# A change to a kernel

A Trainium2 kernel in raw Bass. Each change is traced through the code before it is run; then its result is given, and at the end why.

## The inputs

From the reference program:

~~~python
kernel_name = 'mk_cond_seq_d4_seqx_r4_28f910'
~~~

The reference program's inputs, by name, type and shape:

~~~text
x: float32 [64, 64, 512]
itok_B_1_2: int32 [64]
itok_B_17_1546: int32 [64]
_lenS: int32 [64]
L0_cond_W_down: float32 [3, 512, 256]
L0_cond_b_down: float32 [3, 256]
L0_cond_W_up: float32 [3, 256, 512]
L0_cond_b_up: float32 [3, 512]
L0_cond_gamma: float32 [3, 512]
L0_cond_beta: float32 [3, 512]
L1_cond_Wq: float32 [512, 512]
L1_cond_Wk: float32 [512, 512]
L1_cond_Wv: float32 [512, 512]
L1_cond_Wp: float32 [512, 512]
L1_cond_bp: float32 [512]
L1_cond_cW1: float32 [512, 2048]
L1_cond_cb1: float32 [2048]
L1_cond_cW2: float32 [2048, 512]
L1_cond_cb2: float32 [512]
L1_cond_mW1: float32 [1024, 2048]
L1_cond_mb1: float32 [2048]
L1_cond_mW2: float32 [2048, 512]
L1_cond_mb2: float32 [512]
L2_cond_W_down: float32 [3, 512, 256]
L2_cond_b_down: float32 [3, 256]
L2_cond_W_up: float32 [3, 256, 512]
L2_cond_b_up: float32 [3, 512]
L2_cond_gamma: float32 [3, 512]
L2_cond_beta: float32 [3, 512]
L3_cond_W_down: float32 [3, 512, 256]
L3_cond_b_down: float32 [3, 256]
L3_cond_W_up: float32 [3, 256, 512]
L3_cond_b_up: float32 [3, 512]
L3_cond_ln_w: float32 [3, 512]
L3_cond_ln_b: float32 [3, 512]
~~~

## The kernel

This version passes the check below. Parts that the changes do not touch are left out, as marked.

~~~python
from contextlib import ExitStack
import concourse.bass as bass
from concourse import mybir
F32 = mybir.dt.float32
F32R = mybir.dt.float32r
I32 = mybir.dt.int32
ALU = mybir.AluOpType
ACT = mybir.ActivationFunctionType
AX = mybir.AxisListType.X
P = 128
NSEQ = 64
LEN = 64
D = 512
KD = D // P
BN = 256
KB = BN // P
ROLES = 3
HID = 4 * D
CH = HID // D
GS = 8
NG = NSEQ // GS + ROLES - 1
SLOTS = NG * GS
GT = GS * LEN // P
# ... lines 24 to 26 left out
SBT = NSEQ * LEN // SB
TT = SBT // P
NH = SBT // 512
HT = TT // NH
XP = 4
# ... lines 32 to 35 left out
WROW = KD * BN + KB * D + KB
def product(pe, out, terms):
    last = None
    for i, ((lh, ll), (rh, rl)) in enumerate(terms):
        pe.matmul(out, lh, rh, start=(i == 0), stop=False)
        pe.matmul(out, lh, rl, start=False, stop=False)
        last = pe.matmul(out, ll, rh, start=False, stop=(i == len(terms) - 1))
    return last
def route(nc, consts, roles, codes, cb2):
    tab_src, tab_dst, tab_row, target_bias, ident = consts
    with ExitStack() as ctx:
        def sb(name, shape, dt=F32):
            return ctx.enter_context(nc.sbuf_tensor(name, shape, dt))
        def sem(name):
            return ctx.enter_context(nc.semaphore(name))
# ... lines 51 to 55 left out
        before = sb("before", [NSEQ, NSEQ])
# ... lines 57 to 60 left out
        place = sb("place", [NSEQ, ROLES])
# ... lines 62 to 79 left out
        ps_slot = ctx.enter_context(nc.psum_tensor("ps_slot", [P, 512], F32))
# ... lines 81 to 87 left out
        def _(sp):
            sp.dma_start(role_i[:], roles).then_inc(small_in, 16)
            sp.dma_start(codes_i[:], codes.broadcast_to([P, NSEQ])).then_inc(small_in, 16)
            sp.dma_start(cb2_sb[:], cb2).then_inc(small_in, 16)
        @block.gpsimd
        def _(pool):
            pool.memset(ident[:], 0.0).then_inc(made, 1)
# ... lines 95 to 114 left out
        def _(v):
            steps = [0]
            def step(ins):
                ins.then_inc(dve, 1)
                steps[0] += 1
                v.wait_ge(dve, steps[0])
# ... lines 121 to 131 left out
            step(v.tensor_scalar(up_r[:], up_i[:], -GS, None, ALU.bitwise_and))
            step(v.memset(base[:], 0.0))
            step(v.tensor_copy(base[:, 1:2], up_r[:, 0:1]))
            step(v.tensor_tensor(base[:, 2:3], base[:, 1:2], up_r[:, 1:2], ALU.add))
            step(v.tensor_tensor(place[:], base[:], ps_rank[:, 0:ROLES], ALU.add))
            step(v.tensor_tensor(placed[:], place[:], onehot[:], ALU.mult))
            step(v.reduce_sum(slot[:], placed[:], axis=AX))
            step(v.tensor_scalar(off_slot[:], iota_slot[:], -1.0, seq_off[:], ALU.mult, ALU.add))
            step(v.scalar_tensor_tensor(out=at_slot[:], in0=iota_slot[:], scalar=slot[:], in1=off_slot[:],
                                        op0=ALU.is_equal, op1=ALU.mult))
            step(v.tensor_copy(at_row[:], at_slot[:].rearrange("b (s a) -> b s a", a=1)
                               .broadcast_to([NSEQ, SLOTS, SROWS])))
            assert steps[0] == 19
            step(v.tensor_scalar(past1[:], iota_grp[:], base[0:1, 1:2], None, ALU.is_ge))
            step(v.tensor_scalar(past2[:], iota_grp[:], base[0:1, 2:3], None, ALU.is_ge))
            step(v.tensor_tensor(role_at[:], past1[:], past2[:], ALU.add))
            for layer in range(3):
                step(v.tensor_scalar(tab_row[:, layer * NG:(layer + 1) * NG], role_at[:],
                                     float(ROLES * layer), None, ALU.add))
            v.wait_ge(slots, 1)
            step(v.scalar_tensor_tensor(out=rows[:], in0=ps_slot[:, 0:NG], scalar=float(SROWS),
                                        in1=slot_rows[:], op0=ALU.mult, op1=ALU.add))
            step(v.tensor_copy(tab_dst[:, NG:2 * NG], rows[:]))
            for half in range(2):
                step(v.tensor_scalar(tab_src[:, half * NG:(half + 1) * NG], rows[:], float(NROWS - 1), None, ALU.min))
            step(v.tensor_copy(tab_dst[:, 0:NG], rows[:]))
        @block.tensor
        def _(pe):
            pe.wait_ge(made, 11)
            pe.wait_ge(dve, 3)
            pe.matmul(ps_rank[:, 0:ROLES], before[:], onehot[:], start=True, stop=True)
            pe.matmul(ps_rank[:, ROLES:2 * ROLES], ones[:], onehot[:], start=True, stop=True)\
                .then_inc(ranks, 1)
            pe.wait_ge(dve, 19)
            for n in range(NG):
                last = pe.matmul(ps_slot[:, n:n + 1], at_row[:, n * GS:(n + 1) * GS, :].rearrange("b s r -> b (s r)"),
                                 ones[:, 0:1], start=True, stop=True)
# ... lines 169 to 202 stand in the diff
        neg_mean = pair("neg_mean", [P, GT])
# ... lines 204 to 315 stand in the diff
                pe.wait_ge(fold_in[f], 32)
                for m in tiles:
# ... lines 318 to 543 stand in the diff
    w_raw = [w[:, 0:KD * D] for w in w_rows]
    NA, NBU, NC = 2 * CH + 1, 2 * CH + 1, CH
    TILES = KD * NH
    HTILES = 2 * CH * TILES
    with ExitStack() as ctx:
        place = [nc.sbuf_base]
        def sb(name, shape, dt=F32, at=None):
            size = 1
            for x in shape[1:]:
                size *= x
            if at is None:
                at = (place[0] + 31) // 32 * 32
                place[0] = at + 4 * size
                where[name] = at
            return nc.alloc_sbuf_tensor_at(name, shape, dt, offset=at)
        where = {}
        def sem(name):
            return ctx.enter_context(nc.semaphore(name))
        x_tok = sb("x_tok", [P, TT, D])
        base = x_tok[:].rearrange("p t n -> p (t n)")
        cms = base.rearrange("p (k n) -> p k n", k=KD)
        acc = sb("acc", [P, KD, SBT])
        xc_hi = sb("xc_hi", [P, KD, SBT], F32R)
        xc_lo = sb("xc_lo", [P, KD, SBT], F32R)
        o_hi = sb("o_hi", [P, KD, SBT], F32R, at=places["o_hi"])
        o_lo = sb("o_lo", [P, KD, SBT], F32R, at=places["o_lo"])
        h_hi = sb("h_hi", [P, KD, SBT], F32R)
        h_lo = sb("h_lo", [P, KD, SBT], F32R)
        a_hi = h_hi[:].rearrange("p k n -> p (k n)")[:, 0:KD * 512].rearrange("p (k n) -> p k n", k=KD)
        a_lo = h_lo[:].rearrange("p k n -> p (k n)")[:, 0:KD * 512].rearrange("p (k n) -> p k n", k=KD)
        yT = sb("yT", [P, KD, 512], at=where["h_hi"] + 4 * KD * 512)
        stage = sb("stage", [P, TT, D], at=where["h_lo"])
        w_hi = {s: sb(f"w_hi{s}", [P, KD, D], F32R) for s in "ABC"}
        w_lo = {s: sb(f"w_lo{s}", [P, KD, D], F32R, at=places["first_c"] if s == "C" else None) for s in "ABC"}
        g = [sb(f"g{i}", [P, 512]) for i in range(2)]
        probs = sb("probs", [P, HT, P])
        probsT = sb("probsT", [P, HT, P])
# ... lines 581 to 584 left out
        bias = sb("bias_cols", [P, 2 * HID // P + 2 * KD])
        cb1, mb1 = bias[:, 0:HID // P], bias[:, HID // P:2 * HID // P]
        bp, mb2 = bias[:, 2 * HID // P:2 * HID // P + KD], bias[:, 2 * HID // P + KD:]
        bank = [ctx.enter_context(nc.psum_tensor(f"bank{i}", [P, 512], F32)) for i in range(8)]
        x_in = [sem(f"x_in{i}") for i in range(XP)]
        bias_in = sem("bias_in")
        stored = [sem(f"stored{i}") for i in range(2)]
        hi_done = {s: sem(f"hi_done{s}") for s in "ABC"}
        lo_done = {s: sem(f"lo_done{s}") for s in "ABC"}
        tr_done = sem("tr_done")
        xraw_done = sem("xraw_done")
        xhi_done = sem("xhi_done")
        xlo_done = sem("xlo_done")
        y_mm = sem("y_mm")
        y_done = sem("y_done")
# ... lines 600 to 617 left out
        gelu_done = sem("gelu_done")
        hhi_done = sem("hhi_done")
        hlo_done = sem("hlo_done")
# ... lines 621 to 628 left out
        met = sem("met")
        def settled(eng):
            eng.sem_inc(met, 1)
# ... lines 632 to 635 left out
        def _(sp):
            def load_a(s, k, unit):
                sp.wait_ge(lo_done["A"], NA * s + k)
                sp.dma_start(w_raw[0], unit).then_inc(raw_in[0], 16)
            def load_bc(s, before_b, before_c, unit):
                sp.wait_ge(lo_done["B"], NBU * s + before_b)
                settled(sp)
                sp.wait_ge(lo_done["C"], NC * s + before_c)
                sp.dma_start(w_raw[1], unit).then_inc(raw_in[1], 16)
            def load_x(s):
                for i in range(XP):
                    sp.dma_start(x_tok[:, i * XT:(i + 1) * XT, :], src[bass.ds(s * SBT + i * XT * P, XT * P), :]
                                 .rearrange("(t p) n -> p t n", p=P)).then_inc(x_in[i], 16)
            sp.dma_start(bias[:], bias_cols).then_inc(bias_in, 16)
            load_x(0)
            for i, to in enumerate((fold_m, fold_v)):
                sp.wait_ge(raw_in[i], 16)
                sp.dma_start(to, w_raw[i]).then_inc(fold_stored, 16)
            sp.wait_ge(fold_stored, 32)
            def super_block(s, more):
# ... lines 656 to 660 left out
                for c in range(CH):
# ... lines 662 to 664 left out
                    if more and c == 0:
                        sp.wait_ge(sum_ready, TILES * s + TILES)
                        load_x(s + 1)
                for t in range(TT):
                    sp.wait_ge(fin_done, TT * s + TT + t + 1)
                    sp.dma_start(dst[bass.ds(s * SBT + t * P, P), :], stage[:, t, :]).then_inc(stored[t % 2], 16)
                for i in range(2):
                    sp.wait_ge(stored[i], 8 * TT * s + 8 * TT)
# ... lines 673 to 677 left out
        def _(pe):
# ... lines 679 to 682 left out
            def super_block(s):
                for t in range(TT):
                    if t % XT == 0:
                        pe.wait_ge(x_in[t // XT], 16 * s + 16)
                    pe.wait_ge(fin_done, TT * s + t + 1)
                    for k in range(KD):
                        last = pe.transpose(bank[t][:, k * P:(k + 1) * P], x_tok[:, t, k * P:(k + 1) * P], ident[:])
                    last.then_inc(tr_done, 1)
                def query(n):
                    pe.wait_ge(xlo_done, TT * s + HT * (n + 1))
                    for m in range(KD):
                        product(pe, bank[m][:], unit_terms("A", m, xc_hi, xc_lo, n)).then_inc(y_mm, 1)
                def scores(n):
                    pe.wait_ge(y_done, TILES * s + KD * (n + 1))
                    if n == 0:
                        pe.wait_ge(xlo_done, TT * s + HT + 1)
                    for i in range(HT):
                        t = HT * n + i
                        for k in range(KD):
                            last = pe.matmul(bank[4 + n][:, i * P:(i + 1) * P], yT[:, k, i * P:(i + 1) * P],
                                             acc[:, k, t * P:(t + 1) * P], start=(k == 0), stop=(k == KD - 1))
                    last.then_inc(s_mm, 1)
                def turn_probs(n):
                    pe.wait_ge(probs_done, 2 * NH * s + 2 * (n + 1))
                    for i in range(HT):
                        last = pe.transpose(bank[6 + n][:, i * P:(i + 1) * P], probs[:, i, :], ident[:])
                    last.then_inc(pt_mm, 1)
                def attend(n):
                    pe.wait_ge(pt_done, NH * s + n + 1)
                    for i in range(HT):
                        for k in range(KD):
                            last = pe.matmul(bank[i][:, k * P:(k + 1) * P], x_tok[:, HT * n + i, k * P:(k + 1) * P],
                                             probsT[:, i, :], start=True, stop=True)
                        last.then_inc(av_mm, 1)
# ... lines 717 to 737 left out
                def hidden(c, q, units):
                    n, j = q % NH, q // NH
                    if q >= 4:
                        pe.wait_ge(gelu_done, HTILES * s + TILES * c + q - 3)
                    product(pe, bank[q % 4][:], units(j, n)).then_inc(hid_mm, 1)
                def out_tiles(c, slot_b):
                    pe.wait_ge(lo_done["B"], slot_b)
                    for n in range(NH):
                        pe.wait_ge(hlo_done, HTILES * s + TILES * c + TILES - NH + 1 + n)
                        for m in range(KD):
# ... lines 748 to 750 left out
                            product(pe, bank[4 + r % 4][:], unit_terms("B", m, h_hi, h_lo, n)).then_inc(out_mm, 1)
# ... lines 752 to 758 left out
                with pe.Fori(0, CH) as c:
# ... lines 760 to 767 left out
                    for q in range(4):
# ... lines 769 to 771 left out
                        for i, ((lh, ll), (rh, rl)) in enumerate(unit_terms("C", j, xc_hi, xc_lo, n)):
                            pe.matmul(bank[q][:], lh, rh, start=False, stop=False)
                            pe.matmul(bank[q][:], lh, rl, start=False, stop=False)
                            last = pe.matmul(bank[q][:], ll, rh, start=False, stop=(i == KD - 1))
                        last.then_inc(hid_mm, 1)
# ... lines 777 to 780 left out
                for t in range(TT):
                    if t % HT == 0:
                        pe.wait_ge(acc_done, HTILES * (s + 1) - TILES + KD * (t // HT + 1))
                    for m in range(KD):
                        last = pe.transpose(bank[t][:, m * P:(m + 1) * P], acc[:, m, t * P:(t + 1) * P], ident[:])
                    last.then_inc(fin_mm, 1)
# ... lines 787 to 789 left out
        def _(act):
            def split(slot, n_raw, raw=None):
                i = 0 if slot == "A" else 1
                act.wait_ge(raw_in[i], 16 * n_raw)
                act.activation(w_hi[slot][:].rearrange("p k n -> p (k n)"), w_raw[i] if raw is None else raw, ACT.Copy).then_inc(hi_done[slot], 1)
            def super_block(s):
                nb = (NBU + NC) * s
                for t in range(TT):
                    act.wait_ge(tr_done, TT * s + t + 1)
                    tile = bank[t][:].rearrange("p (k t) -> p k t", k=KD)
                    act.activation(acc[:, :, t * P:(t + 1) * P], tile, ACT.Copy).then_inc(xraw_done, 1)
                    act.activation(xc_hi[:, :, t * P:(t + 1) * P], tile, ACT.Copy).then_inc(xhi_done, 1)
                def query(n):
                    for m in range(KD):
                        act.wait_ge(y_mm, TILES * s + KD * n + m + 1)
                        act.activation(yT[:, m, :], bank[m][:], ACT.Copy).then_inc(y_done, 1)
# ... lines 806 to 808 left out
                def turned(n):
# ... lines 810 to 816 left out
                def output(n):
                    for m in range(KD):
                        act.wait_ge(o_mm, TILES * s + KD * n + m + 1)
                        act.activation(o_hi[:, m, cols(n)], bank[4 + 2 * (m % 2)][:], ACT.Identity,
                                       bias=bp[:, m:m + 1]).then_inc(ohi_done, 1)
# ... lines 822 to 833 left out
                def chunk(c, bias_at):
                    for q in range(TILES):
                        n, j = q % NH, q // NH
                        at = HTILES * s + TILES * c + q + 1
# ... lines 838 to 841 left out
                        act.activation(g[q % 2][:], bank[q % 4][:], ACT.Gelu,
                                       bias=bias_at(j)).then_inc(gelu_done, 1)
# ... lines 844 to 867 left out
        def _(v):
# ... lines 869 to 873 left out
            def super_block(s):
# ... lines 875 to 878 left out
                def softmax(n):
                    v.wait_ge(s_mm, NH * s + n + 1)
                    at = NH * s + n
# ... lines 882 to 901 left out
                def attended(n):
                    for i in range(HT):
                        v.wait_ge(ahi_done, TT * s + HT * n + i + 1)
                        cs = slice(i * P, (i + 1) * P)
# ... lines 906 to 921 left out
                def hidden_lo(c):
                    for q in range(TILES):
                        n, j = q % NH, q // NH
                        v.wait_ge(hhi_done, HTILES * s + TILES * c + q + 1)
                        v.tensor_tensor(h_lo[:, j, cols(n)], g[q % 2][:], h_hi[:, j, cols(n)].bitcast(F32),
                                        ALU.subtract).then_inc(hlo_done, 1)
# ... lines 928 to 968 left out
        def _(pool):
# ... lines 970 to 985 left out
def build(nc, x, roles, codes, cb2, wqT, wkT, wvT, wp, w_packed, rows_packed,
          units_a, units_b, units_c, bias_cols, out):
    def scratch(name, shape):
        return nc.dram_tensor(name, shape, F32, kind="Internal").ap()
# ... lines 990 to 993 left out
    mid = scratch("mid", (3 * NG * P, GT * D))
    with ExitStack() as ctx:
        def sb(name, shape, dt=F32):
            return ctx.enter_context(nc.sbuf_tensor(name, shape, dt))
        consts = (sb("tab_src", [P, 2 * NG], I32), sb("tab_dst", [P, 2 * NG], I32), sb("tab_row", [1, 3 * NG], I32),
                  sb("target_bias", [P, KD, NSEQ]), sb("ident", [P, P]))
        route(nc, consts, roles, codes, cb2)
        w_raw = [sb(f"w_raw{i}", [P, WROW]) for i in range(2)]
        place = (nc.sbuf_base + 31) // 32 * 32
# ... lines 1003 to 1006 left out
        raw_in = [ctx.enter_context(nc.semaphore(f"raw_in{i}")) for i in range(2)]
        fold_in = [ctx.enter_context(nc.semaphore(f"fold_in{i}")) for i in range(2)]
# ... lines 1009 to 1033 left out
    w_packed = np.concatenate([packed_linear(w_down), packed_linear(w_up),
                               np.stack([column_tiles(b) for b in b_down])], axis=-1)
# ... lines 1036 to 1061 left out
~~~

## The check

Each version is built for the chip and then run in the instruction-level simulator with its race detector on. The run must end, and the outputs must be finite and agree with the reference within bounds. A version can fail by a data race, a semaphore race, a deadlock, NaN or inf, wrong values, a read of memory that it has not written, or a refusal by the build. The simulator fills memory that was never written with NaN and refuses most reads of bytes that still belong to an earlier tile.

## Change 1, to the kernel above

~~~diff
--- before.py
+++ after.py
@@ -169,34 +169,43 @@
             last.then_inc(slots, 1)
 def ffn_layers(nc, tag, consts, layers, src, mid, dst, w_packed, rows_packed, w_raw, fold=None):
     tab_src, tab_dst, tab_row, _, ident = consts
-    NJ = NG * len(layers)
+    NL = len(layers)
+    NJ = NG * NL
+    NX = NG if NL > 1 else 6
+    NB = ROLES * NL
+    HALF = GT // 2
     with ExitStack() as ctx:
-        def sb(name, shape, dt=F32):
-            return ctx.enter_context(nc.sbuf_tensor(f"{tag}_{name}", shape, dt))
+        spare = nc.sbuf_base - 4 * (5 * KD * D + 8)
+        place = [(nc.sbuf_base + 127) // 128 * 128]
+        def sb(name, shape, dt=F32, at=None):
+            size = 1
+            for n in shape[1:]:
+                size *= n
+            if at is None:
+                at = (place[0] + 127) // 128 * 128
+                place[0] = at + 4 * size
+            return nc.alloc_sbuf_tensor_at(f"{tag}_{name}", shape, dt, offset=at)
         def pair(name, shape, dt=F32):
             return [sb(f"{name}{u}", shape, dt) for u in range(2)]
         def sem(name):
             return ctx.enter_context(nc.semaphore(f"{tag}_{name}"))
-        src_row = pair("src_row", [P, 1], I32)
-        dst_row = pair("dst_row", [P, 1], I32)
-        row_ready = sem("row_ready")
-        out_row_ready = sem("out_row_ready")
-        x_tok = pair("x_tok", [P, GT, D])
-        x_bias = pair("x_bias", [P, GT, D])
+        IN_SPARE = 5 if NL > 1 else 0
+        x = [sb(f"x{i}", [P, GT, D], at=spare + 4 * GT * D * i if i < IN_SPARE else None) for i in range(NX)]
         xT_hi = sb("xT_hi", [P, KD, 512], F32R)
         xT_lo = sb("xT_lo", [P, KD, 512], F32R)
         wd_hi = pair("wd_hi", [P, KD, BN], F32R)
         wd_lo = pair("wd_lo", [P, KD, BN], F32R)
         wu_hi = pair("wu_hi", [P, KB, D], F32R)
         wu_lo = pair("wu_lo", [P, KB, D], F32R)
-        bias_down = pair("bias_down", [P, KB])
-        bias_up = pair("bias_up", [P, D])
-        gain = pair("gain", [P, 2, D])
-        g = pair("g", [P, 512])
         h_hi = pair("h_hi", [P, KB, 512], F32R)
         h_lo = pair("h_lo", [P, KB, 512], F32R)
-        y = pair("y", [P, GT, D])
-        normed = pair("normed", [P, GT, D])
+        gain = pair("gain", [P, 2, D])
+        up_rows = sb("up_rows", [P, NB * D], F32R)
+        raw_rows = sb("raw_rows", [P, NB * D])
+        pick = sb("pick", [P, P], F32R)
+        src_row = pair("src_row", [P, 1], I32)
+        dst_row = pair("dst_row", [P, 1], I32)
+        bias_down = pair("bias_down", [P, KB])
         stats = sb("stats", [P, GT, 6])
         mean_var = sb("mean_var", [P, GT, 2])
         var_eps = pair("var_eps", [P, GT])
@@ -204,112 +213,125 @@
         power = sb("power", [P, GT])
         rstd = pair("rstd", [P, GT])
         shift = pair("shift", [P, GT])
-        bank = [ctx.enter_context(nc.psum_tensor(f"{tag}_bank{i}", [P, 512], F32)) for i in range(8)]
-        bank_T, bank_D, bank_U = bank[0:4], bank[4:6], bank[6:8]
-        x_in = [sem(f"x_in{u}") for u in range(2)]
+        turned = [ctx.enter_context(nc.psum_tensor(f"{tag}_turned{i}", [P, HALF, KD * P], F32)) for i in range(2)]
+        bank_D = [ctx.enter_context(nc.psum_tensor(f"{tag}_down{i}", [P, 512], F32)) for i in range(KB)]
+        bank_U = [ctx.enter_context(nc.psum_tensor(f"{tag}_up{i}", [P, 512], F32)) for i in range(2)]
+        x_in = [sem(f"x_in{i}") for i in range(NX)]
+        stored = [sem(f"stored{i}") for i in range(NX)]
         w_in = [sem(f"w_in{u}") for u in range(2)]
-        bup_in = [sem(f"bup_in{u}") for u in range(2)]
         gain_in = [sem(f"gain_in{u}") for u in range(2)]
-        stored = [sem(f"stored{u}") for u in range(2)]
+        rows_in = sem("rows_in")
+        pick_made = sem("pick_made")
+        rows_zeroed = sem("rows_zeroed")
+        rows_hi = sem("rows_hi")
+        rows_lo = sem("rows_lo")
+        row_ready = sem("row_ready")
+        out_row_ready = sem("out_row_ready")
+        const_ready = sem("const_ready")
         tr_done = sem("tr_done")
-        down_done = sem("down_done")
-        up_done = sem("up_done")
         xhi_done = sem("xhi_done")
         xlo_done = sem("xlo_done")
+        wdhi_done = sem("wdhi_done")
+        wdlo_done = sem("wdlo_done")
+        wuhi_done = sem("wuhi_done")
+        wulo_done = sem("wulo_done")
+        down_done = sem("down_done")
         gelu_done = sem("gelu_done")
         hhi_done = sem("hhi_done")
         hlo_done = sem("hlo_done")
-        wdhi_done = sem("wdhi_done")
-        wuhi_done = sem("wuhi_done")
-        wdlo_done = sem("wdlo_done")
-        wulo_done = sem("wulo_done")
-        xb_done = sem("xb_done")
+        up_done = sem("up_done")
         y_done = sem("y_done")
         bn_done = sem("bn_done")
         aggr_done = sem("aggr_done")
-        met = sem("met")
-        const_ready = sem("const_ready")
         moments_done = sem("moments_done")
         rstd_done = sem("rstd_done")
         norm_done = sem("norm_done")
         mul_done = sem("mul_done")
         add_done = sem("add_done")
+        last_mul = sem("last_mul")
+        last_add = sem("last_add")
         fold_mm = sem("fold_mm")
-        def steps(eng, step):
-            for j in range(4):
-                step(j, j // 2, j % 2)
-            with eng.Fori(2, NJ // 2 - 1) as h:
-                step(2 * h, h, 0)
-                step(2 * h + 1, h, 1)
-            step(NJ - 2, NJ // 2 - 1, 0)
-            step(NJ - 1, NJ // 2 - 1, 1)
-        def is_int(j, *values):
-            return isinstance(j, int) and j in values
-        def settled(eng):
-            eng.sem_inc(met, 1)
         block = ctx.enter_context(nc.Block())
         @block.sync
         def _(sp):
             def row_of(j):
-                return sp.value_load(tab_row[0:1, bass.ds(j + NG * layers[0], 1)], min_val=0, max_val=3 * ROLES - 1)
-            def load(j, h, u):
-                row = row_of(j)
-                sp.dma_start(w_raw[u][:], w_packed[bass.ds(row, 1)].rearrange("a p n -> (a p) n")).then_inc(w_in[u], 16)
-                sp.dma_start(bias_up[u][:], rows_packed[bass.ds(row, 1), 0, :].broadcast_to([P, D])).then_inc(bup_in[u], 16)
-            def load_gain(j, h, u):
-                sp.dma_start(gain[u][:].rearrange("p a n -> p (a n)"),
+                at = layers[j // NG] * NG + j % NG
+                return sp.value_load(tab_row[0:1, at:at + 1], min_val=0, max_val=3 * ROLES - 1)
+            def load_weights(j):
+                if j >= 2:
+                    sp.wait_ge(wdhi_done, 2 * (j - 2) + 2)
+                    sp.wait_ge(wdlo_done, j - 1)
+                    sp.wait_ge(wulo_done, j - 1)
+                sp.dma_start(w_raw[j % 2][:], w_packed[bass.ds(row_of(j), 1)].rearrange("a p n -> (a p) n"))\
+                  .then_inc(w_in[j % 2], 16)
+            def load_gain(j):
+                if j >= 2:
+                    sp.wait_ge(add_done, 2 * (j - 2) + 2)
+                sp.dma_start(gain[j % 2][:].rearrange("p a n -> p (a n)"),
                              rows_packed[bass.ds(row_of(j), 1), 1:3, :].rearrange("r a n -> r (a n)").broadcast_to([P, 2 * D]))\
-                  .then_inc(gain_in[u], 16)
-            load(0, 0, 0)
-            load(1, 0, 1)
-            ahead_steps = (1, 2, 3, NJ - 2, NJ - 1)
-            def step(j, h, u):
-                if not is_int(j, NJ - 2, NJ - 1):
-                    sp.wait_ge(xb_done, j + 1)
-                    sp.wait_ge(wdlo_done, j + 1)
-                    sp.wait_ge(wdhi_done, 2 * j + 2)
-                    sp.wait_ge(wulo_done, j + 1)
-                    settled(sp)
-                    load(j + 2, h + 1, u)
-                if not is_int(j, 0, 1):
-                    sp.wait_ge(add_done, GT * j - GT)
-                    settled(sp)
-                load_gain(j, h, u)
-                if fold and is_int(j, *ahead_steps):
-                    to, of, loaded = fold[0][ahead_steps.index(j)]
+                  .then_inc(gain_in[j % 2], 16)
+            load_weights(0)
+            sp.wait_ge(rows_zeroed, 1)
+            for p in (0, 32):
+                sp.dma_start(raw_rows[p:p + 1, :].rearrange("p (r n) -> p r n", r=NB),
+                             rows_packed[layers[0] * ROLES:layers[0] * ROLES + NB, 0:1, :].rearrange("r a n -> a r n"))\
+                  .then_inc(rows_in, 16)
+            load_weights(1)
+            ahead = (1, 2, 3, NJ - 2, NJ - 1)
+            for j in range(NJ):
+                if j + 2 < NJ:
+                    load_weights(j + 2)
+                load_gain(j)
+                if fold and j in ahead:
+                    to, of, loaded = fold[0][ahead.index(j)]
                     sp.dma_start(to, of).then_inc(loaded, 16)
-            steps(sp, step)
         @block.tensor
         def _(pe):
-            def transposes(j, h, u):
-                pe.wait_ge(x_in[u], 16 * (h + 1))
+            def transposes(j):
+                if j < NG:
+                    pe.wait_ge(x_in[j % NX], 16 * (j // NX + 1))
+                else:
+                    pe.wait_ge(add_done, 2 * (j - NG) + 2)
+                if j:
+                    pe.wait_ge(xlo_done, 2 * j)
                 for t in range(GT):
-                    if not is_int(j, 0):
-                        pe.wait_ge(xlo_done, GT * j - GT + t + 1)
                     for k in range(KD):
-                        last = pe.transpose(bank_T[t][:, k * P:(k + 1) * P],
-                                            x_tok[u][:, t, k * P:(k + 1) * P], ident[:])
-                    last.then_inc(tr_done, 1)
-            def down(j, h, u):
-                pe.wait_ge(xlo_done, GT * j + GT)
+                        last = pe.transpose(turned[t // HALF][:, t % HALF, k * P:(k + 1) * P],
+                                            x[j % NX][:, t, k * P:(k + 1) * P], ident[:])
+                    if t % HALF == HALF - 1:
+                        last.then_inc(tr_done, 1)
+            def down(j):
+                u = j % 2
+                pe.wait_ge(xlo_done, 2 * j + 2)
                 pe.wait_ge(wdlo_done, j + 1)
                 for m in range(KB):
-                    if not is_int(j, 0):
-                        pe.wait_ge(gelu_done, KB * j - KB + m + 1)
+                    if j:
+                        pe.wait_ge(hlo_done, KB * (j - 1) + m + 1)
                     ms = slice(m * P, (m + 1) * P)
                     product(pe, bank_D[m][:], [((wd_hi[u][:, k, ms], wd_lo[u][:, k, ms]),
                                                 (xT_hi[:, k, :], xT_lo[:, k, :])) for k in range(KD)])\
                         .then_inc(down_done, 1)
-            def up(j, h, u):
+            def up(j):
+                u = j % 2
+                at = layers[j // NG] * NG + j % NG
+                row = pe.value_load(tab_row[0:1, at:at + 1], min_val=layers[0] * ROLES, max_val=layers[0] * ROLES + NB - 1)
+                own = up_rows[:, bass.ds(row * D - layers[0] * ROLES * D, D)]
                 pe.wait_ge(hlo_done, KB * j + KB)
                 pe.wait_ge(wulo_done, j + 1)
+                if j == 0:
+                    pe.wait_ge(rows_lo, 1)
+                    pe.wait_ge(pick_made, 2)
                 for t in range(GT):
-                    if not (is_int(j, 0) and t < 2):
+                    if j or t >= 2:
                         pe.wait_ge(y_done, GT * j + t - 1)
                     ts = slice(t * P, (t + 1) * P)
-                    product(pe, bank_U[t % 2][:], [((h_hi[u][:, k, ts], h_lo[u][:, k, ts]),
-                                                    (wu_hi[u][:, k, :], wu_lo[u][:, k, :])) for k in range(KB)])\
-                        .then_inc(up_done, 1)
+                    pe.matmul(bank_U[t % 2][:], pick[:], own, start=True, stop=False)
+                    for k in range(KB):
+                        pe.matmul(bank_U[t % 2][:], h_hi[u][:, k, ts], wu_hi[u][:, k, :], start=False, stop=False)
+                        pe.matmul(bank_U[t % 2][:], h_hi[u][:, k, ts], wu_lo[u][:, k, :], start=False, stop=False)
+                        last = pe.matmul(bank_U[t % 2][:], h_lo[u][:, k, ts], wu_hi[u][:, k, :],
+                                         start=False, stop=(k == KB - 1))
+                    last.then_inc(up_done, 1)
             def fold_tiles(f, tiles):
                 _, pairs, fold_in, raw_in = fold
                 left, right = pairs[f]
@@ -318,226 +340,228 @@
                     if f:
                         pe.wait_ge(raw_in[0], 16 // KD * (m + 1))
                     for k in range(KD):
-                        last = pe.matmul(bank_T[m][:], left[:, k * D + m * P:k * D + (m + 1) * P],
+                        last = pe.matmul(turned[m // HALF][:, m % HALF, :], left[:, k * D + m * P:k * D + (m + 1) * P],
                                          right[:, k * D:(k + 1) * D], start=(k == 0), stop=(k == KD - 1))
                     last.then_inc(fold_mm, 1)
-            transposes(0, 0, 0)
-            def step(j, h, u):
-                down(j, h, u)
-                if not is_int(j, NJ - 1):
-                    transposes(j + 1, h + u, 1 - u)
+            transposes(0)
+            for j in range(NJ):
+                down(j)
+                if j + 1 < NJ:
+                    transposes(j + 1)
                 elif fold:
                     fold_tiles(0, range(KD // 2))
-                if not is_int(j, 0):
-                    up(j - 1, h - 1 + u, 1 - u)
-                if fold and is_int(j, NJ - 1):
+                if j:
+                    up(j - 1)
+                if fold and j == NJ - 1:
                     fold_tiles(0, range(KD // 2, KD))
-            steps(pe, step)
-            up(NJ - 1, NJ // 2 - 1, 1)
+            up(NJ - 1)
             if fold:
                 fold_tiles(1, range(KD))
         @block.scalar
         def _(act):
-            def split_down(j, h, u):
-                act.wait_ge(w_in[u], 16 * (h + 1))
+            def split_down(j):
+                u = j % 2
+                act.wait_ge(w_in[u], 16 * (j // 2 + 1))
+                if j >= 2:
+                    act.wait_ge(down_done, KB * (j - 2) + KB)
                 act.activation(wd_hi[u][:].rearrange("p k n -> p (k n)"), w_raw[u][:, 0:KD * BN], ACT.Copy).then_inc(wdhi_done, 1)
                 act.activation(bias_down[u][:], w_raw[u][:, KD * BN + KB * D:WROW], ACT.Copy).then_inc(wdhi_done, 1)
-            def split_up(j, h, u):
-                if not is_int(j, 0, 1):
-                    act.wait_ge(up_done, GT * j - GT)
+            def split_up(j):
+                u = j % 2
+                if j >= 2:
+                    act.wait_ge(up_done, GT * (j - 2) + GT)
                 act.activation(wu_hi[u][:].rearrange("p k n -> p (k n)"),
                                w_raw[u][:, KD * BN:KD * BN + KB * D], ACT.Copy).then_inc(wuhi_done, 1)
-            def transposed_hi(j, h, u):
-                for t in range(GT):
-                    act.wait_ge(tr_done, GT * j + t + 1)
-                    act.activation(xT_hi[:, :, t * P:(t + 1) * P],
-                                   bank_T[t][:].rearrange("p (k t) -> p k t", k=KD), ACT.Copy).then_inc(xhi_done, 1)
-            def gelu(j, h, u):
+            def transposed_hi(j):
+                for i in range(2):
+                    act.wait_ge(tr_done, 2 * j + i + 1)
+                    cs = slice(i * HALF * P, (i + 1) * HALF * P)
+                    act.activation(xT_hi[:, :, cs].rearrange("p k (i t) -> p i k t", i=HALF),
+                                   turned[i][:].rearrange("p i (k t) -> p i k t", k=KD), ACT.Copy).then_inc(xhi_done, 1)
+            def gelu(j):
                 act.wait_ge(wdhi_done, 2 * j + 2)
                 for m in range(KB):
                     act.wait_ge(down_done, KB * j + m + 1)
-                    if not is_int(j, 0):
-                        act.wait_ge(hlo_done, KB * j - KB + m + 1)
-                    act.activation(g[m][:], bank_D[m][:], ACT.Gelu, bias=bias_down[u][:, m:m + 1]).then_inc(gelu_done, 1)
+                    act.activation(bank_D[m][:], bank_D[m][:], ACT.Gelu, bias=bias_down[j % 2][:, m:m + 1]).then_inc(gelu_done, 1)
                     act.wait_ge(gelu_done, KB * j + m + 1)
-                    act.activation(h_hi[u][:, m, :], g[m][:], ACT.Copy).then_inc(hhi_done, 1)
-            def norm(j, h, u):
+                    act.activation(h_hi[j % 2][:, m, :], bank_D[m][:], ACT.Copy).then_inc(hhi_done, 1)
+            def norm(j):
                 act.wait_ge(rstd_done, 2 * j + 2)
                 for t in range(GT):
-                    act.activation(y[u][:, t, :], y[u][:, t, :], ACT.Identity,
-                                   scale=rstd[u][:, t:t + 1], bias=shift[u][:, t:t + 1]).then_inc(norm_done, 1)
+                    act.activation(x[j % NX][:, t, :], x[j % NX][:, t, :], ACT.Identity,
+                                   scale=rstd[j % 2][:, t:t + 1], bias=shift[j % 2][:, t:t + 1]).then_inc(norm_done, 1)
             def folded(f):
                 for m in range(KD):
                     act.wait_ge(fold_mm, KD * f + m + 1)
-                    act.activation(w_raw[f][:, m * D:(m + 1) * D], bank_T[m][:], ACT.Copy).then_inc(fold[3][f], 16 // KD)
-            split_down(0, 0, 0)
-            transposed_hi(0, 0, 0)
-            def step(j, h, u):
-                split_up(j, h, u)
-                gelu(j, h, u)
-                if not is_int(j, NJ - 1):
-                    split_down(j + 1, h + u, 1 - u)
-                    transposed_hi(j + 1, h + u, 1 - u)
-                if not is_int(j, 0, 1):
-                    norm(j - 2, h - 1, u)
-            steps(act, step)
-            norm(NJ - 2, NJ // 2 - 1, 0)
+                    act.activation(w_raw[f][:, m * D:(m + 1) * D], turned[m // HALF][:, m % HALF, :], ACT.Copy)\
+                       .then_inc(fold[3][f], 16 // KD)
+            split_down(0)
+            act.wait_ge(rows_in, 32)
+            act.wait_ge(rows_zeroed, 2)
+            act.activation(up_rows[0:64, :], raw_rows[0:64, :], ACT.Copy).then_inc(rows_hi, 1)
+            transposed_hi(0)
+            for j in range(NJ):
+                split_up(j)
+                gelu(j)
+                if j + 1 < NJ:
+                    split_down(j + 1)
+                    transposed_hi(j + 1)
+                if j >= 2:
+                    norm(j - 2)
+            norm(NJ - 2)
             if fold:
                 act.wait_ge(wdlo_done, NJ)
                 act.wait_ge(wulo_done, NJ)
                 folded(0)
-            norm(NJ - 1, NJ // 2 - 1, 1)
+            norm(NJ - 1)
             if fold:
                 folded(1)
         @block.vector
         def _(v):
-            def split_down(j, h, u):
+            def split_down(j):
+                u = j % 2
                 v.wait_ge(wdhi_done, 2 * j + 1)
                 v.tensor_tensor(wd_lo[u][:].rearrange("p k n -> p (k n)"), w_raw[u][:, 0:KD * BN],
                                 wd_hi[u][:].bitcast(F32).rearrange("p k n -> p (k n)"), ALU.subtract).then_inc(wdlo_done, 1)
-            def split_up(j, h, u):
+            def split_up(j):
+                u = j % 2
                 v.wait_ge(wuhi_done, j + 1)
                 v.tensor_tensor(wu_lo[u][:].rearrange("p k n -> p (k n)"), w_raw[u][:, KD * BN:KD * BN + KB * D],
-                                   wu_hi[u][:].bitcast(F32).rearrange("p k n -> p (k n)"), ALU.subtract).then_inc(wulo_done, 1)
-            def transposed_lo(j, h, u, t):
-                v.wait_ge(xhi_done, GT * j + t + 1)
-                v.tensor_tensor(xT_lo[:, :, t * P:(t + 1) * P], bank_T[t][:].rearrange("p (k t) -> p k t", k=KD),
-                                xT_hi[:, :, t * P:(t + 1) * P].bitcast(F32), ALU.subtract).then_inc(xlo_done, 1)
-            def hidden_lo(j, h, u, m):
+                                wu_hi[u][:].bitcast(F32).rearrange("p k n -> p (k n)"), ALU.subtract).then_inc(wulo_done, 1)
+            def transposed_lo(j, i):
+                v.wait_ge(xhi_done, 2 * j + i + 1)
+                cs = slice(i * HALF * P, (i + 1) * HALF * P)
+                v.tensor_tensor(xT_lo[:, :, cs].rearrange("p k (i t) -> p i k t", i=HALF),
+                                turned[i][:].rearrange("p i (k t) -> p i k t", k=KD),
+                                xT_hi[:, :, cs].bitcast(F32).rearrange("p k (i t) -> p i k t", i=HALF),
+                                ALU.subtract).then_inc(xlo_done, 1)
+            def hidden_lo(j, m):
                 v.wait_ge(hhi_done, KB * j + m + 1)
-                v.tensor_tensor(h_lo[u][:, m, :], g[m][:], h_hi[u][:, m, :].bitcast(F32), ALU.subtract).then_inc(hlo_done, 1)
-            def shift_gain(j, h, u, t):
-                v.wait_ge(mul_done, GT * j + t + 1)
-                v.tensor_tensor(normed[u][:, t, :], normed[u][:, t, :], gain[u][:, 1, :], ALU.add).then_inc(add_done, 1)
-            def residual(j, h, u, t):
-                if t == 0:
-                    v.wait_ge(xb_done, j + 1)
-                    if not is_int(j, 0, 1):
-                        v.wait_ge(mul_done, GT * j - GT)
+                v.tensor_tensor(h_lo[j % 2][:, m, :], bank_D[m][:], h_hi[j % 2][:, m, :].bitcast(F32),
+                                ALU.subtract).then_inc(hlo_done, 1)
+            def residual(j, t):
                 v.wait_ge(up_done, GT * j + t + 1)
-                v.tensor_tensor(y[u][:, t, :], bank_U[t % 2][:], x_bias[u][:, t, :], ALU.add).then_inc(y_done, 1)
-            def statistics(j, h, u, t):
+                v.tensor_tensor(x[j % NX][:, t, :], bank_U[t % 2][:], x[j % NX][:, t, :], ALU.add).then_inc(y_done, 1)
+            def statistics(j, t):
                 v.wait_ge(y_done, GT * j + t + 1)
-                v.bn_stats(stats[:, t, :], y[u][:, t, :]).then_inc(bn_done, 1)
-            def aggregate(j, h, u):
-                v.wait_ge(bn_done, GT * j + GT)
-                settled(v)
+                v.bn_stats(stats[:, t, :], x[j % NX][:, t, :]).then_inc(bn_done, 1)
+            def aggregate(j):
+                u = j % 2
                 for t in range(GT):
+                    v.wait_ge(bn_done, GT * j + t + 1)
                     v.bn_aggr(mean_var[:, t, :], stats[:, t, :]).then_inc(aggr_done, 1)
-                if not is_int(j, 0, 1):
-                    v.wait_ge(rstd_done, 2 * j - 2)
+                if j >= 2:
+                    v.wait_ge(rstd_done, 2 * (j - 2) + 2)
                 v.wait_ge(aggr_done, GT * j + GT)
                 v.tensor_scalar(var_eps[u][:], mean_var[:, :, 1], LN_EPS, None, ALU.add).then_inc(moments_done, 1)
                 v.tensor_scalar(neg_mean[u][:], mean_var[:, :, 0], -1.0, None, ALU.mult).then_inc(moments_done, 1)
-            split_down(0, 0, 0)
+            split_down(0)
+            v.wait_ge(rows_hi, 1)
+            v.tensor_tensor(up_rows[32:33, :], raw_rows[32:33, :], up_rows[32:33, :].bitcast(F32), ALU.subtract)\
+             .then_inc(rows_lo, 1)
+            for i in range(2):
+                transposed_lo(0, i)
+            for j in range(NJ):
+                split_up(j)
+                hidden_lo(j, 0)
+                if j + 1 < NJ:
+                    split_down(j + 1)
+                hidden_lo(j, 1)
+                if j + 1 < NJ:
+                    transposed_lo(j + 1, 0)
+                if j:
+                    residual(j - 1, 0)
+                if j + 1 < NJ:
+                    transposed_lo(j + 1, 1)
+                if j:
+                    residual(j - 1, 1)
+                    statistics(j - 1, 0)
+                    residual(j - 1, 2)
+                    statistics(j - 1, 1)
+                    residual(j - 1, 3)
+                    statistics(j - 1, 2)
+                    statistics(j - 1, 3)
+                    aggregate(j - 1)
+            j = NJ - 1
             for t in range(GT):
-                transposed_lo(0, 0, 0, t)
-            def step(j, h, u):
-                hidden_lo(j, h, u, 0)
-                split_up(j, h, u)
-                hidden_lo(j, h, u, 1)
-                if not is_int(j, NJ - 1):
-                    split_down(j + 1, h + u, 1 - u)
-                for t in range(GT):
-                    if not is_int(j, NJ - 1):
-                        transposed_lo(j + 1, h + u, 1 - u, t)
-                    if not is_int(j, 0) and 1 <= t <= 2:
-                        residual(j - 1, h - 1 + u, 1 - u, t - 1)
-                for t in range(GT):
-                    if not is_int(j, 0):
-                        statistics(j - 1, h - 1 + u, 1 - u, t)
-                        if t < GT - 2:
-                            residual(j - 1, h - 1 + u, 1 - u, t + 2)
-                    if not is_int(j, 0, 1):
-                        shift_gain(j - 2, h - 1, u, t)
-                if not is_int(j, 0):
-                    aggregate(j - 1, h - 1 + u, 1 - u)
-            steps(v, step)
+                residual(j, t)
+                statistics(j, t)
+            aggregate(j)
+            v.wait_ge(gain_in[j % 2], 16 * (j // 2 + 1))
             for t in range(GT):
-                residual(NJ - 1, NJ // 2 - 1, 1, t)
-                shift_gain(NJ - 2, NJ // 2 - 1, 0, t)
-                statistics(NJ - 1, NJ // 2 - 1, 1, t)
-            aggregate(NJ - 1, NJ // 2 - 1, 1)
-            for t in range(GT):
-                shift_gain(NJ - 1, NJ // 2 - 1, 1, t)
+                v.wait_ge(norm_done, GT * j + t + 1)
+                v.tensor_tensor(x[j % NX][:, t, :], x[j % NX][:, t, :], gain[j % 2][:, 0, :], ALU.mult).then_inc(last_mul, 1)
+                if t:
+                    v.wait_ge(last_mul, t)
+                    v.tensor_tensor(x[j % NX][:, t - 1, :], x[j % NX][:, t - 1, :], gain[j % 2][:, 1, :], ALU.add).then_inc(last_add, 1)
+            v.wait_ge(last_mul, GT)
+            v.tensor_tensor(x[j % NX][:, GT - 1, :], x[j % NX][:, GT - 1, :], gain[j % 2][:, 1, :], ALU.add).then_inc(last_add, 1)
         @block.gpsimd
         def _(pool):
-            def add_bias(j, h, u):
-                pool.wait_ge(x_in[u], 16 * (h + 1))
-                pool.wait_ge(bup_in[u], 16 * (h + 1))
-                if not is_int(j, 0, 1):
-                    pool.wait_ge(y_done, GT * j - GT)
-                pool.tensor_tensor(x_bias[u][:], x_tok[u][:],
-                                   bias_up[u][:].rearrange("p (a n) -> p a n", a=1).broadcast_to([P, GT, D]),
-                                   ALU.add).then_inc(xb_done, 1)
-            def rstd_shift(j, h, u):
-                pool.wait_ge(const_ready, 1)
+            def rstd_shift(j):
+                u = j % 2
                 pool.wait_ge(moments_done, 2 * j + 2)
                 pool.tensor_tensor(rstd[u][:], var_eps[u][:], power[:], ALU.pow).then_inc(rstd_done, 1)
                 pool.wait_ge(rstd_done, 2 * j + 1)
                 pool.tensor_tensor(shift[u][:], neg_mean[u][:], rstd[u][:], ALU.mult).then_inc(rstd_done, 1)
-            def multiply_gain(j, h, u):
-                pool.wait_ge(gain_in[u], 16 * (h + 1))
-                if not is_int(j, 0, 1):
-                    pool.wait_ge(stored[u], 16 * h)
-                for t in range(GT):
-                    pool.wait_ge(norm_done, GT * j + t + 1)
-                    pool.tensor_tensor(normed[u][:, t, :], y[u][:, t, :], gain[u][:, 0, :], ALU.mult).then_inc(mul_done, 1)
-            def either(j, first, second):
-                if len(layers) == 1:
-                    first()
-                elif isinstance(j, int):
-                    (first if j < NG else second)()
+            def gain_shift(j):
+                u = j % 2
+                pool.wait_ge(gain_in[u], 16 * (j // 2 + 1))
+                for i in range(2):
+                    ts = slice(i * HALF, (i + 1) * HALF)
+                    pool.wait_ge(norm_done, GT * j + (i + 1) * HALF)
+                    pool.tensor_tensor(x[j % NX][:, ts, :], x[j % NX][:, ts, :],
+                                       gain[u][:, 0:1, :].broadcast_to([P, HALF, D]), ALU.mult).then_inc(mul_done, 1)
+                for i in range(2):
+                    ts = slice(i * HALF, (i + 1) * HALF)
+                    pool.wait_ge(mul_done, 2 * j + i + 1)
+                    pool.tensor_tensor(x[j % NX][:, ts, :], x[j % NX][:, ts, :],
+                                       gain[u][:, 1:2, :].broadcast_to([P, HALF, D]), ALU.add).then_inc(add_done, 1)
+            def gather(j):
+                pool.tensor_copy(src_row[j % 2][:], tab_src[:, j:j + 1]).then_inc(row_ready, 1)
+                if j >= NX:
+                    pool.wait_ge(stored[j % NX], 16 * (j // NX))
+                pool.wait_ge(row_ready, j + 1)
+                pool.indirect_dma_start(out=x[j % NX][:].rearrange("p t n -> p (t n)"), out_offset=None, in_=src,
+                                        in_offset=bass.IndirectOffsetOnAxis(ap=src_row[j % 2][:], axis=0))\
+                    .then_inc(x_in[j % NX], 16)
+            def scatter(j):
+                g = j % NG
+                pool.tensor_copy(dst_row[g % 2][:], tab_dst[:, NG + g:NG + g + 1]).then_inc(out_row_ready, 1)
+                if j == NJ - 1:
+                    pool.wait_ge(last_add, GT)
                 else:
-                    with pool.If(j < NG):
-                        first()
-                    with pool.Else():
-                        second()
-            def gather(j, h, u):
-                pool.tensor_copy(src_row[u][:], tab_src[:, bass.ds(j, 1)]).then_inc(row_ready, 1)
-                pool.wait_ge(row_ready, j + 1)
-                settled(pool)
-                to = x_tok[u][:].rearrange("p t n -> p (t n)")
-                def sequences():
-                    pool.indirect_dma_start(out=to, out_offset=None, in_=src,
-                                            in_offset=bass.IndirectOffsetOnAxis(ap=src_row[u][:], axis=0)).then_inc(x_in[u], 16)
-                def first_layers():
-                    pool.dma_start(to, mid[bass.ds(j * P, P), :]).then_inc(x_in[u], 16)
-                either(j, sequences, first_layers)
-            def scatter(j, h, u):
-                pool.wait_ge(add_done, GT * j + GT)
-                pool.tensor_copy(dst_row[u][:], tab_dst[:, bass.ds(j + NG * (2 - len(layers)), 1)]).then_inc(out_row_ready, 1)
-                pool.wait_ge(out_row_ready, j + 1)
-                settled(pool)
-                of = normed[u][:].rearrange("p t n -> p (t n)")
-                def first_layers():
-                    pool.dma_start(mid[bass.ds((j + NG) * P, P), :], of).then_inc(stored[u], 16)
-                def sequences():
-                    pool.indirect_dma_start(out=dst, out_offset=bass.IndirectOffsetOnAxis(ap=dst_row[u][:], axis=0),
-                                            in_=of, in_offset=None).then_inc(stored[u], 16)
-                either(j, first_layers if len(layers) > 1 else sequences, sequences)
+                    pool.wait_ge(add_done, 2 * j + 2)
+                pool.wait_ge(out_row_ready, g + 1)
+                pool.indirect_dma_start(out=dst, out_offset=bass.IndirectOffsetOnAxis(ap=dst_row[g % 2][:], axis=0),
+                                        in_=x[j % NX][:].rearrange("p t n -> p (t n)"), in_offset=None)\
+                    .then_inc(stored[j % NX], 16)
+            pool.memset(raw_rows[:], 0.0).then_inc(rows_zeroed, 1)
+            pool.memset(up_rows[:].bitcast(F32), 0.0).then_inc(rows_zeroed, 1)
+            pool.wait_ge(rows_zeroed, 2)
+            gather(0)
+            gather(1)
             pool.memset(power[:], -0.5).then_inc(const_ready, 1)
-            gather(0, 0, 0)
-            gather(1, 0, 1)
-            def step(j, h, u):
-                add_bias(j, h, u)
-                if not is_int(j, NJ - 2, NJ - 1):
-                    pool.wait_ge(tr_done, GT * j + GT)
-                    pool.wait_ge(xb_done, j + 1)
-                    gather(j + 2, h + 1, u)
-                if not is_int(j, 0, 1):
-                    multiply_gain(j - 2, h - 1, u)
-                    scatter(j - 2, h - 1, u)
-                if not is_int(j, 0):
-                    rstd_shift(j - 1, h - 1 + u, 1 - u)
-            steps(pool, step)
-            multiply_gain(NJ - 2, NJ // 2 - 1, 0)
-            scatter(NJ - 2, NJ // 2 - 1, 0)
-            rstd_shift(NJ - 1, NJ // 2 - 1, 1)
-            multiply_gain(NJ - 1, NJ // 2 - 1, 1)
-            scatter(NJ - 1, NJ // 2 - 1, 1)
-            for u in range(2):
-                pool.wait_ge(stored[u], 16 * (NJ // 2))
+            pool.memset(pick[:].bitcast(F32), 0.0).then_inc(const_ready, 1)
+            pool.wait_ge(const_ready, 2)
+            for i, p in enumerate((0, 32)):
+                pool.memset(pick[p:p + 1, :].bitcast(F32), 1.0).then_inc(pick_made, 1)
+                pool.wait_ge(pick_made, i + 1)
+            for j in range(NJ):
+                if j + 2 < NG:
+                    gather(j + 2)
+                if j >= 2:
+                    rstd_shift(j - 2)
+                    gain_shift(j - 2)
+                    if j - 2 >= NJ - NG:
+                        scatter(j - 2)
+            rstd_shift(NJ - 2)
+            gain_shift(NJ - 2)
+            scatter(NJ - 2)
+            rstd_shift(NJ - 1)
+            scatter(NJ - 1)
+            for i in range(NX):
+                pool.wait_ge(stored[i], 16 * ((NG - 1 - i) // NX + 1))
 def core_layer(nc, consts, early, units_a, units_b, units_c, fold_m, fold_v, bias_cols, src, dst):
     _, _, _, target_bias, ident = consts
     w_rows, first_c, places, raw_in = early
~~~

### Trace

1. Hunks, in order.
- Hunk 1: `sb` becomes a manual allocator; `x` becomes NX buffers, five of them at `spare` when NL > 1; new `up_rows` (F32R), `raw_rows`, `pick` (F32R); `g`, `y`, `normed`, `x_bias`, `bias_up` go.
- Hunk 2: PSUM becomes `turned` (2 tensors of 2 banks), `bank_D` (2), `bank_U` (2); new semaphores; `Fori` loops become Python loops; SP loads rows into partitions 0 and 32 of `raw_rows`; PE `up` opens with `pick` times `own`, a register-offset slice.
- Hunk 3: fold outputs go to `turned`; Gelu runs in place on `bank_D`; norm, gain and residual run in place on `x`; GpSimd memsets, gather, scatter; `mid` is no longer used.

2. Constants. NG = 8 + 2 = 10, GT = 4, HALF = 2, KB = 2, KD = 4. The calls of `ffn_layers` are left out. Three layer tables and the `either` branch indicate one call with NL = 1 (NJ = 10, NX = 6, NB = 3) and one with NL = 2 (NJ = 20, NX = 10, NB = 6). PSUM: 2·2 + 2 + 2 = 8 banks, which fits.

3. SBUF for NL = 2, in KiB per partition: five `x` 40, `xT` 16, `wd` 16, `wu` 16, `h` 16, `gain` 8, `up_rows` 12, `raw_rows` 12, `pick` 0.5: about 137. `spare` lies 4·(10240 + 8) = 40992 bytes below `sbuf_base`, and five `x` need 40960, so they end 32 bytes short of the base. Who owns those bytes is in lines 1003 to 1006, left out. The fold's early loads at j = 1, 2, 3 have targets that are left out as well, so overlap cannot be decided.

4. `w_raw[u]` reload. `load_weights(j)` waits `wdhi_done` ≥ 2(j−2)+2, `wdlo_done` ≥ j−1, `wulo_done` ≥ j−1. For j = 2 that is 2, 1, 1: both ScalarE down copies, VectorE's `wd_lo`, and `wu_lo`, which itself waits `wuhi_done` ≥ 1. All four readers of step 0 are covered. `load_gain(j)` waits `add_done` ≥ 2j−2, the last GpSimd reader of `gain[u]` at j−2.

5. Is there a cycle on SP? Step 2 issues `load_weights(4)`, then `load_gain(2)` waiting `add_done` ≥ 2. `gain_shift(0)` needs `gain_in[0]` (step 0) and `norm(0)`, in ScalarE step 2 after `split_down(3)`, whose load was issued in SP step 1. `rstd_shift(0)` needs `aggregate(0)`, VectorE step 1. The chain points backwards only.

6. Shared `xT_hi`/`xT_lo`. `transposed_hi(j+1)` waits `tr_done` ≥ 2j+3; on PE `transposes(j+1)` follows `down(j)`, and the Trainium skill, PSUM — Partial Sum Buffer, states that matmuls start and complete in program order. `turned` reuse: `pe.wait_ge(xlo_done, 2 * j)` covers VectorE's reads, which wait `xhi_done`. ScalarE on `turned[0]` and PE on `turned[1]` use different banks.

7. `bank_D[m]`. PE writes; Gelu waits `down_done`; the copy waits `gelu_done`; VectorE waits `hhi_done`; `down(j)` waits `hlo_done` ≥ 2(j−1)+m+1. For j = 1, m = 1 that is 2, the second `hidden_lo(0, ·)`. One engine holds the bank at a time. `h_hi[u]` is rewritten in `gelu(j)` after `down_done` of j, and `up(j−2)` precedes `down(j)` on PE.

8. `bank_U[t % 2]`. `y_done` ≥ 4j+t−1: j = 0, t = 2 gives 1 (residual of tile 0); j = 1, t = 0 gives 3 (tile 2 of step 0). The `pick` matmul carries `start=True` over the whole bank, the rest accumulate.

9. `x` buffers. NL = 1: `gather(6)` waits `stored[0]` ≥ 16; `scatter(0)` is issued in GpSimd step 2, `gather(6)` in step 4. Final counts (9−i)//6+1 give 2,2,2,2,1,1, equal to the scatters 0..9. NL = 2: `transposes(10)` waits `add_done` ≥ 2; scatters run for j = 10..19, one per buffer, matching 16 each. In `gain_shift`, `norm_done` ≥ 4j+2 and 4j+4 order the multiplies, and `mul_done` orders the adds. The last step uses `last_add` ≥ 4.

10. Can `src_row[j % 2]` be rewritten while gather j−2 still reads it? `gather(2)` runs in step 0: `pool.tensor_copy(src_row[0][:], ...)` comes after `gather(0)`, `gather(1)` and waits on `const_ready` and `pick_made` only. No wait on `x_in[0]` precedes it. The old code waited `tr_done` ≥ 4j+4 and `xb_done` before `gather(j+2)`, and both are removed. `gather(3)` likewise overwrites `src_row[1]` right after `gather(2)`. Whether the index is consumed at issue, during descriptor generation, or counts as read until the DMA's semaphore, the Trainium skill does not say. No printed line orders the two accesses, so this is a write-after-read race on the printed waits. `dst_row[g % 2]` has the same form: the copy for g = 2 has no wait on `stored` of g = 0; the old `multiply_gain` waited `stored[u]`, also removed.

11. `stats` and `mean_var`. The old barrier `bn_done` ≥ 4j+4 becomes per-tile waits. `statistics(j, t)` overwrites `stats` after `aggr_done` ≥ 4j was waited in `aggregate(j−1)`. `mean_var` is rewritten by `bn_aggr(j)` after the `tensor_scalar` reads of j−1, with no wait on `moments_done` on VectorE; the two are separated by many waited instructions of the same engine. `rstd[u]` rewritten at j+2 follows `gain_shift(j)`, which waited `norm_done` ≥ 4j+4.

12. New operands. `raw_rows` is zeroed, SP waits `rows_zeroed` ≥ 1; both increments come from GpSimd, so the first is the `raw_rows` memset. ScalarE waits `rows_in` ≥ 32 and `rows_zeroed` ≥ 2. VectorE's two SBUF inputs both start at partition 32. PE waits `rows_lo` and `pick_made` ≥ 2.

13. Are F32R matmul operands produced legally? `pool.memset(pick[:].bitcast(F32), 0.0)` and the memsets of 1.0 write `pick` through an F32 view only, and partitions 64..127 of `up_rows` likewise; both then feed a float32r matmul. Every other F32R operand here is written by ScalarE or VectorE with an F32R output, the hi/lo split existing for that rounding. `pick` has no such producer, so the compiler back end's verifier may refuse an unrounded input. The Trainium skill does not say. A second build risk is twenty unrolled `value_load` calls on PE and forty on SP, where the old code reused registers inside `Fori`.

14. Weighing. Semaphore counts close and no deadlock appears. The build risks of step 13 would come first but rest on builder behaviour that no printed line settles. The fault the printed lines show is step 10: the overwrite of `src_row[0]` in `gather(2)` with no wait on `x_in[0]`, after the guarding waits were removed, met in the first trip on every schedule if the detector holds the index as read until completion. The forecast is a data race, with refusal by the build second.

Verdict before the run: it fails with a data race (chance of passing: 27 in 100).

### Result

The version failed with a data race.

~~~text
RaceCondition: Single-core race (core 0)
WRITE(first_src_row0_199) without proper synchronization with prior op READ(first_src_row0_199) that updates first_x_in0 to 16, but this WRITE only waited on first_x_in0 >= 0.
Prior Instruction I-2234 :  PL DMACopy out=[dt.float32@first_x0_174_set:[[2048, 128], [1, 2048]]] in=[dt.float32@in_x_set:[[2048, 1024], [1, 2048]], dt.int32@first_src_row0_199_set:[[1, 128], [1, 1]], R[Pool_last_index_2232]] queue=qPoolDynamic mode=Copy oob_is_err=True cce_op=AluOpType.bypass single_packet=False ant_dge_precooked=False  update:S[first_x_in0]+=16
Current Instruction I-2247 :  PL TensorCopy wait:S[first_pick_made]>=2 out=[dt.int32@first_src_row0_199_set:[[1, 128], [1, 1]]] in=[dt.int32@tab_src_set+2:[[20, 128], [1, 1]]]  update:S[first_row_ready]++1
~~~

## Trying a fix

Step 10 found it: I-2234 is gather(0), still reading src_row0 until x_in0 reaches 16; I-2247 is gather(2)'s copy, after only pick_made >= 2. Each reused index needs its earlier DMA's completion: x_in before src_row, and stored before dst_row, which has the same slip.

~~~diff
--- before.py
+++ after.py
@@ -519,4 +519,6 @@
                                        gain[u][:, 1:2, :].broadcast_to([P, HALF, D]), ALU.add).then_inc(add_done, 1)
             def gather(j):
+                if j >= 2:
+                    pool.wait_ge(x_in[(j - 2) % NX], 16 * ((j - 2) // NX + 1))
                 pool.tensor_copy(src_row[j % 2][:], tab_src[:, j:j + 1]).then_inc(row_ready, 1)
                 if j >= NX:
@@ -528,4 +530,6 @@
             def scatter(j):
                 g = j % NG
+                if g >= 2:
+                    pool.wait_ge(stored[(g - 2) % NX], 16 * ((g - 2) // NX + 1))
                 pool.tensor_copy(dst_row[g % 2][:], tab_dst[:, NG + g:NG + g + 1]).then_inc(out_row_ready, 1)
                 if j == NJ - 1:
~~~

Each copy now follows the full completion of the DMA that read the same index tile. With NX = 6, gather(8) asks x_in[0] for 32 and scatter(8) asks stored[0] for 32; with NX = 10 every count is 16. The awaited DMAs were issued earlier on GpSimd, so no cycle arises, and no SBUF is added. The remaining risk is a second fault later in the large rewrite, such as overlap through spare or in left-out fold targets. A pass is somewhat more likely. Chance of passing: 66 in 100.

The patched version stopped with an error in the simulator.

~~~text
RuntimeError: Attempt to update semaphore #104 last_add_done but uncleared and last updated by r_slots
~~~

### A second try, on top of the first

The src_row race is gone; a fault that it hid now shows. The message says that semaphore #104, now last_add_done, still carries the update of r_slots, from route. Route's semaphores are released at its end, and numbers are likely reused only once fresh ones run out, without a clear. Before the change each ffn_layers call took 36 semaphores. It now takes 35 + 2 * NX: 47 with NX = 6, 55 with NX = 10, 30 more in all. The lines that give x_in and stored one semaphore per x buffer bring 24 of them. add_done is followed only by last_mul, last_add and fold_mm, so likely four numbers are too many. A repair can save those. Scatters already wait for the scatter two before, so stored needs only two semaphores, which saves 4 + 8 = 12.

~~~diff
--- before.py
+++ after.py
@@ -218,5 +218,5 @@
         bank_U = [ctx.enter_context(nc.psum_tensor(f"{tag}_up{i}", [P, 512], F32)) for i in range(2)]
         x_in = [sem(f"x_in{i}") for i in range(NX)]
-        stored = [sem(f"stored{i}") for i in range(NX)]
+        stored = [sem(f"stored{i}") for i in range(2)]
         w_in = [sem(f"w_in{u}") for u in range(2)]
         gain_in = [sem(f"gain_in{u}") for u in range(2)]
@@ -523,5 +523,5 @@
                 pool.tensor_copy(src_row[j % 2][:], tab_src[:, j:j + 1]).then_inc(row_ready, 1)
                 if j >= NX:
-                    pool.wait_ge(stored[j % NX], 16 * (j // NX))
+                    pool.wait_ge(stored[j % 2], 16 * ((j - NX) // 2 + 1))
                 pool.wait_ge(row_ready, j + 1)
                 pool.indirect_dma_start(out=x[j % NX][:].rearrange("p t n -> p (t n)"), out_offset=None, in_=src,
@@ -531,5 +531,5 @@
                 g = j % NG
                 if g >= 2:
-                    pool.wait_ge(stored[(g - 2) % NX], 16 * ((g - 2) // NX + 1))
+                    pool.wait_ge(stored[g % 2], 16 * (g // 2))
                 pool.tensor_copy(dst_row[g % 2][:], tab_dst[:, NG + g:NG + g + 1]).then_inc(out_row_ready, 1)
                 if j == NJ - 1:
@@ -540,5 +540,5 @@
                 pool.indirect_dma_start(out=dst, out_offset=bass.IndirectOffsetOnAxis(ap=dst_row[g % 2][:], axis=0),
                                         in_=x[j % NX][:].rearrange("p t n -> p (t n)"), in_offset=None)\
-                    .then_inc(stored[j % NX], 16)
+                    .then_inc(stored[g % 2], 16)
             pool.memset(raw_rows[:], 0.0).then_inc(rows_zeroed, 1)
             pool.memset(up_rows[:].bitcast(F32), 0.0).then_inc(rows_zeroed, 1)
@@ -565,6 +565,6 @@
             rstd_shift(NJ - 1)
             scatter(NJ - 1)
-            for i in range(NX):
-                pool.wait_ge(stored[i], 16 * ((NG - 1 - i) // NX + 1))
+            for i in range(2):
+                pool.wait_ge(stored[i], 16 * (NG // 2))
 def core_layer(nc, consts, early, units_a, units_b, units_c, fold_m, fold_v, bias_cols, src, dst):
     _, _, _, target_bias, ident = consts
~~~

Twelve fewer semaphores should keep last_add_done and the three after it off route's numbers. The counts close: gather(6) asks stored[0] for 16, gather(8) for 32, scatter(8) for 64, and the end asks both for 80. Each parity has one scatter in flight, so no partial counts mix. The allocation order is inferred, which is the main risk; a later fault in the two-layer call, which had not finished, is the other. A pass is more likely than not. Chance of passing: 77 in 100.

The patched version passed the check.

The run confirms that every `stored` count closes and that the semaphore error is gone; the patched version was not run on a chip. The patch cures both faults. It allows at most two gathers in flight, where the change let GpSimd issue later ones without waiting for the earlier ones to land. That the numbers run out four short, with no clear on reuse, was guessed from allocation order that no printed line shows. The second message names a semaphore of the call tagged `last`; that this is the two-layer call, as the second try takes it, rests on left-out lines too. `x_in` still has NX semaphores and could be shared by parity too. No run tested the `dst_row` wait alone.

## Why change 1 failed

The rule for the first fault comes from the message: the checker holds an indirect DMA's index read open until the DMA's semaphore reaches its count. The original kernel also had two index buffers. There `pool.wait_ge(tr_done, GT * j + GT)` stood before `gather(j + 2, ...)`, and those transposes had waited on `x_in[u]`; GpSimd itself waited on it in `add_bias`.

`dst_row` had the same reuse. With NL = 2 nothing guarded it. With NL = 1 the `stored` waits of `gather(6)` to `gather(9)` covered g = 2 to 5, and only g = 6 to 9 lacked one.

The second message gives its own rule: a semaphore that takes over a number still holding an earlier owner's updates may not be updated until it is cleared. Semaphores therefore count as a limited resource over the whole kernel.

When an indirect DMA on a chip has finished reading its index tile is not settled by the printed lines or the messages, so harm on a chip is undecided.

The trace in hindsight. Step 10 decided the first fault. Its claim that the `dst_row` copy for g = 2 has no wait on `stored` of g = 0 holds only for NL = 2: with NL = 1, `gather(6)` waits `stored[0]` ≥ 16 earlier in the same GpSimd step. Step 4 counts four readers of `w_raw[u]` where there are five, with the `wu_hi` copy; its waits cover all five. The message settles step 10's doubt for the checker.

Step 13's doubts, the F32 memsets into `pick` and the unrolled `value_load` calls, are closed, since the build succeeded. Step 14 says that the semaphore counts close, but the trace never totals the semaphores themselves, and that total was what the first try's run pointed to. The patched version leaves the `mean_var` reuse of step 11 as it was and passes. Step 2 inferred the two calls from left-out lines, and step 3 left the owner of `spare` undecided; the pass shows no clash there.

To carry over. When a change removes waits before a gather or scatter, or prefetches further ahead, check the index tile of the indirect DMA as well as the data tile: its next write must follow a wait or an explicit drain that implies the DMA's completion semaphore, or go to a buffer of its own. When it adds semaphores per buffer, total them over the whole kernel.
